# A change to a kernel

A Trainium2 kernel in raw Bass. Each change is traced through the code before it is run; then its result is given, and at the end why.

## The inputs

From the reference program:

~~~python
kernel_name = 'mk_lm_tower_d2_tok_ids768_r4_c98f64'
~~~

The reference program's inputs, by name, type and shape:

~~~text
x: int32 [8, 256]
mask_BS_i1_0: int32 [8, 256]
L0_tok_emb_word: float32 [8000, 192]
L0_tok_emb_pos: float32 [1024, 192]
L0_tok_emb_ln_s: float32 [192]
L0_tok_emb_ln_b: float32 [192]
L0_tok_Wq: float32 [4, 192, 192]
L0_tok_bq: float32 [4, 192]
L0_tok_Wk: float32 [4, 192, 192]
L0_tok_bk: float32 [4, 192]
L0_tok_Wv: float32 [4, 192, 192]
L0_tok_bv: float32 [4, 192]
L0_tok_Wo: float32 [4, 192, 192]
L0_tok_bo: float32 [4, 192]
L0_tok_ln1_s: float32 [4, 192]
L0_tok_ln1_b: float32 [4, 192]
L0_tok_W1: float32 [4, 192, 768]
L0_tok_b1: float32 [4, 768]
L0_tok_W2: float32 [4, 768, 192]
L0_tok_b2: float32 [4, 192]
L0_tok_ln2_s: float32 [4, 192]
L0_tok_ln2_b: float32 [4, 192]
L0_attn_W_qkv: float32 [192, 576]
L0_attn_W_proj: float32 [192, 192]
L0_attn_b_proj: float32 [192]
L0_attn_temp: float32 [8, 1, 1]
L0_ffn_Wg: float32 [192, 4]
L0_ffn_bg: float32 [4]
L0_ffn_W1: float32 [4, 192, 768]
L0_ffn_b1: float32 [4, 768]
L0_ffn_W2: float32 [4, 768, 192]
L0_ffn_b2: float32 [4, 192]
L1_attn_Wqkv: float32 [192, 576]
L1_attn_Wproj: float32 [192, 192]
L1_attn_bproj: float32 [192]
L1_ffn_W1: float32 [8, 768, 192]
L1_ffn_b1: float32 [8, 768]
L1_ffn_W2: float32 [8, 192, 768]
L1_ffn_b2: float32 [8, 192]
L1_ffn_Wr1: float32 [192, 192]
L1_ffn_br1: float32 [192]
L1_ffn_Wr2: float32 [8, 192]
L1_ffn_br2: float32 [8]
~~~

## The kernel

This version passes the check below. Parts that the changes do not touch are left out, as marked.

~~~python
from contextlib import ExitStack
import numpy as np
import concourse.bass as bass
from concourse import mybir
ALU = mybir.AluOpType
ACT = mybir.ActivationFunctionType
F32, F32R = mybir.dt.float32, mybir.dt.float32r
F16, BF16, I32 = mybir.dt.float16, mybir.dt.bfloat16, mybir.dt.int32
U32 = mybir.dt.uint32
AX = mybir.AxisListType
P = 128
B, S, D, FF = 8, 256, 192, 768
NT = B * S // P
NG, GT = 4, 4
GW = GT * P
D2 = D - P
LAYERS, HEADS, DH, WIN = 4, 12, 16, 64
FC = FF // P
VOCAB = 8000
SEG = 960
NEG_IN = -2.0 ** 100
NEG_OUT = -3e38
PAIRS_G = 24
PAIRS = NG * PAIRS_G
PROBS = 6
XC_H, XC_D = 8, 24
class Sig:
    AHEAD = 32
    def __init__(self, ctx, nc, name, per=0, base=None):
        self.sem, self.per = ctx.enter_context(nc.semaphore(name)), per
        self.base = self.AHEAD if base is None else base
    def start(self, eng):
        eng.sem_inc(self.sem, self.base)
    def at(self, turn, n):
        return self.base + turn * self.per + n
class Chain:
    def __init__(self, ctx, nc, eng, name, alone=None):
        self.alone = alone
        self.eng, self.sem, self.n, self.turn, self.stride, self.base = (
            eng, ctx.enter_context(nc.semaphore(name)), 0, 0, 0, 0)
    def mark(self, ins):
        ins.then_inc(self.sem, 1)
        self.n += 1
        return self.n
    def done(self, n):
        self.eng.wait_ge(self.sem, self.base + self.turn * self.stride + n)
        if self.alone:
            self.alone(self.eng)
    def link(self, ins):
        self.done(self.mark(ins))
    def enter(self, turn, stride):
        self.base, self.n, self.turn, self.stride = self.base + self.n, 0, turn, stride
    def round_up(self):
        assert 0 < self.n < self.stride, self.n
        self.done(self.n)
        self.eng.sem_inc(self.sem, self.stride - self.n)
    def leave(self, turns):
        self.base, self.n, self.turn, self.stride = self.base + turns * self.stride, 0, 0, 0
def build_tower(nc, a, out, stop=None):
    ctx = ExitStack()
    with ctx:
        def sb(name, shape, dt=F32):
            return ctx.enter_context(nc.sbuf_tensor(name, shape, dt))
        def sig(name, per=0, base=None):
            return Sig(ctx, nc, name, per, base)
        ident = sb("ident", [P, P])
        lo_rows = sb("lo_rows", [P, 1])
# ... lines 68 to 73 left out
        hb = sb("hb", [P, NT, D])
        xx = sb("xx", [P, 3, NT * P], F32R)
        qs = sb("qs", [P, 2, 3, GW], F32R)
        kh = sb("kh", [P, 2, 3, GW], F32R)
# ... lines 78 to 94 left out
        raw = sb("raw", [P, 2, SEG])
        wa = [sb(f"wa_{n}", [P, SEG], F32R) for n in ("hi", "lo", "second", "second_lo")]
        wb = [sb(f"wb_{n}", [P, SEG], F32R) for n in ("hi", "lo", "second", "second_lo")]
        w2 = [sb(f"w2_{j}", [P, FC, D]) for j in range(2)]
        fbuf = sb("fbuf", [P, 4, GW])
        bqk = sb("bqk", [P, 6])
        b1 = [sb(f"b1_{j}", [P, FC]) for j in range(2)]
        row_bv, row_bo = sb("row_bv", [P, D]), sb("row_bo", [P, D])
        row_b2 = [sb(f"row_b2_{j}", [P, D]) for j in range(2)]
        ln_s, ln_b = sb("ln_s", [P, 2, D]), sb("ln_b", [P, 2, D])
        tok = sb("tok", [P, NT], I32)
        tokf = qf[:, 0, 0:2 * NT].rearrange("p (a n) -> p a n", a=2)
        toku = sb("toku", [P, NT], U32)
        xc_temp = sb("xc_temp", [P, 2])
        room = v3[:, :, :, :, :, :].rearrange("p a b c d e -> p (a b c d e)").bitcast(F32)
        def over(n, *dims):
            nonlocal room
            got, room = room[:, 0:n], room[:, n:]
            return got.rearrange(*dims[:1], **dims[1]) if dims else got
        xc_mask = over(2 * 96, "p (s n) -> p s n", dict(s=2))
        xc_wp = over(2 * D, "p (s n) -> p s n", dict(s=2))
        xc_one = over(96)
        xc_nh = over(4)
        xc_norm = over(2 * 4, "p (s n) -> p s n", dict(s=2))
        xc_s = over(4 * 96, "p (a s n) -> p a s n", dict(a=2, s=2))
        xc_small = over(8, "p (s n) -> p s n", dict(s=4))
        xc_at = over(2 * 96, "p (s n) -> p s n", dict(s=2))
        prefer = sb("prefer", [P, 8])
        gt = [qf[:, 0, j * 8 * NT:(j + 1) * 8 * NT].rearrange("p (t n) -> p t n", n=8) for j in range(3)]
        gm = [qf[:, 0, (24 + j) * NT:(25 + j) * NT] for j in range(3)]
        gate = qf[:, 1, 0:8 * NT].rearrange("p (t n) -> p t n", n=8)
        row_bg, row_br2 = sb("row_bg", [P, 4]), sb("row_br2", [P, 8])
        br1 = sb("br1", [P, 2])
        wr2 = sb("wr2", [P, 2, 8])
        bank = [ctx.enter_context(nc.psum_tensor(f"bank{i}", [P, 512], F32)) for i in range(8)]
        BX, BS, BM, BT, BV, BU, BY = [0, 1], [0, 1, 2], [3, 4, 5], [4, 5], [6, 7], [2, 3], [4, 5, 6, 7]
        BO = [2, 3, 4, 5]
        L = LAYERS
        const_in = sig("const_in", base=0)
        tok_in = sig("tok_in", base=0)
        gathered = sig("gathered", base=0)
        tok_ok = sig("tok_ok", base=0)
        zeroed = sig("zeroed", base=0)
        mask_in, mask_ok = sig("mask_in", base=0), sig("mask_ok", base=0)
        rows_x = sig("rows_x", per=16 * 3, base=0)
        rows_bo = sig("rows_bo", per=16, base=0)
        rows_y = sig("rows_y", per=16 * 8, base=0)
        wa_ready, wb_ready = sig("wa_ready", per=1, base=0), sig("wb_ready", per=1, base=0)
        h_ready = sig("h_ready", per=2 * NT, base=NT)
        hb_ready = sig("hb_ready", per=2 * NT, base=NT)
        mv_ready = sig("mv_ready", per=2 * NG, base=NG)
        rstd_ready = sig("rstd_ready", per=2 * NG, base=NG)
        xt_done = sig("xt_done", per=3 * NT)
        xh_ready = sig("xh_ready", per=3 * NT)
        xx_ready = sig("xx_ready", per=3 * NT)
        proj_done = sig("proj_done", per=10 * NG)
        qf_ready = sig("qf_ready", per=6 * NG)
        qk_ready = sig("qk_ready", per=6 * NG)
        vf_ready = sig("vf_ready", per=4 * NG)
        v3_ready = sig("v3_ready", per=4 * NG)
        s_done = sig("s_done", per=2 * PAIRS)
        max_ready = sig("max_ready", per=2 * PAIRS)
        exp_done = sig("exp_done", per=2 * PAIRS)
        pad_ready = sig("pad_ready", per=NT)
        t_done = sig("t_done", per=PAIRS)
        hi_ready, lo_ready = sig("hi_ready", per=PAIRS), sig("lo_ready", per=PAIRS)
        pv_done = sig("pv_done", per=PAIRS)
        att_ready = sig("att_ready", per=NT)
        o_done = sig("o_done", per=NT)
        o_read = sig("o_read", per=NT)
        u_done = sig("u_done", per=NG * FC)
        f_ready = sig("f_ready", per=NG * FC)
        y_done = sig("y_done", per=NG * FC)
        y_read = sig("y_read", per=NT)
        out_done = sig("out_done", base=0)
        passed = {nc.vector.engine: sig("vector_passed", base=0), nc.gpsimd.engine: sig("pool_passed", base=0)}
        tok_hidden = (u_done, f_ready, y_done, y_read)
        xn_ready = sig("xn_ready")
        xc_qk_done, xc_v_done = sig("xc_qk_done"), sig("xc_v_done")
        xc_qk_ready, xc_v_ready = sig("xc_qk_ready"), sig("xc_v_ready")
        xc_gram_done, xc_norm_ready, xc_pow_ready = sig("xc_gram_done"), sig("xc_norm_ready"), sig("xc_pow_ready")
        xc_s_ready, xc_e_ready, xc_p_ready = sig("xc_s_ready"), sig("xc_e_ready"), sig("xc_p_ready")
        xc_k_ready, xc_kt_done = sig("xc_k_ready"), sig("xc_kt_done")
        xc_pt_done, xc_pt_ready = sig("xc_pt_done"), sig("xc_pt_ready")
        xc_y_done, xc_y_ready = sig("xc_y_done"), sig("xc_y_ready")
        xc_o_done, xc_o_ready = sig("xc_o_done"), sig("xc_o_ready")
        gates_done, gates_ready = sig("gates_done"), sig("gates_ready")
        r_done, r_ready = sig("router_hidden_done"), sig("router_hidden_ready")
        g2_done, g2_max, g2_exp = sig("router_done"), sig("router_max"), sig("router_exp")
        aux_in = sig("aux_in", base=0)
        seg_q_in, seg_q_ready = sig("att1_segment_in", base=0), sig("att1_segment_ready")
        sum_ready = sig("sum_ready")
        moe = []
        for m, name in enumerate(("moe0", "moe1")):
            moe.append(dict(
                hidden=(sig(name + "_u_done", per=NG * FC), sig(name + "_f_ready", per=NG * FC),
                        sig(name + "_y_done", per=NG * FC), sig(name + "_y_read", per=NT)),
                seg_in=sig(name + "_segment_in", per=16 * 4, base=0),
                seg_ready=sig(name + "_segment_ready", per=1)))
        block = ctx.enter_context(nc.Block())
        def alone(eng):
            eng.sem_inc(passed[eng.engine].sem, 1)
        def pe_transpose(pe, it, k, t, src, ready, turn, n):
            pe.wait_ge(ready.sem, ready.at(turn, n))
            pe.wait_ge(xx_ready.sem, xx_ready.at(it, k * NT + t - 1))
            for c in range(2):
                last = nc.tensor.transpose(bank[BX[t % 2]][:, c * P:c * P + P],
                                           src[:, t, c * P:c * P + P], ident[:, :])
            last.then_inc(xt_done.sem, 1)
        def pe_features(o, w, c0, g):
            tk, c = slice(g * GW, g * GW + GW), slice(c0, c0 + P)
            hi, lo, second, second_lo = w
            nc.tensor.matmul(o, hi[:, c], xx[:, 0, tk], start=True, stop=False)
            nc.tensor.matmul(o, hi[:, c], xx[:, 2, tk], start=False, stop=False)
            nc.tensor.matmul(o, lo[:, c], xx[:, 0, tk], start=False, stop=False)
            nc.tensor.matmul(o, second[:, c], xx[:, 1, tk], start=False, stop=False)
            return nc.tensor.matmul(o, second_lo[0:D2, c], xx[0:D2, 1, tk], start=False, stop=True)
        def pe_tokens(o, w, c0, n, t):
            tk, c = slice(t * P, t * P + P), slice(c0, c0 + n)
            hi, lo, second, second_lo = w
            nc.tensor.matmul(o, xx[:, 0, tk], hi[:, c], start=True, stop=False)
            nc.tensor.matmul(o, xx[:, 0, tk], lo[:, c], start=False, stop=False)
            nc.tensor.matmul(o, xx[:, 2, tk], hi[:, c], start=False, stop=False)
            nc.tensor.matmul(o, xx[:, 1, tk], second[:, c], start=False, stop=False)
            return nc.tensor.matmul(o, xx[0:D2, 1, tk], second_lo[0:D2, c], start=False, stop=True)
        def projection_at(g, i):
            return bank[BM[i % 3 if g == 0 else 0]]
        def pe_qkv(pe, it, g, i, wa):
            n = 10 * g + i
            proj_read(pe, it, n - (3 if g == 0 else 1))
            o = projection_at(g, i)
            if i < 6:
                last = pe_features(o[:, :], wa, i * P, g)
            else:
                last = pe_tokens(o[:, 0:D], wa, FF, D, GT * g + i - 6)
            last.then_inc(proj_done.sem, 1)
        def proj_read(pe, it, n):
            g, i = n // 10, n % 10
            if n < 0:
                return
            if i < 6:
                pe.wait_ge(qk_ready.sem, qk_ready.at(it, 6 * g + i + 1))
            else:
                pe.wait_ge(vf_ready.sem, vf_ready.at(it, 4 * g + i - 6 + 1))
        def where(u):
            return u // (2 * HEADS), u // HEADS % 2, u % HEADS
        def keys(qt, banded):
            return slice(qt * WIN, qt * WIN + D) if banded else slice(0, S)
        def scores_at(u, n):
            return bank[BS[u % 3]][:, 0:n]
        def beside(tile, xx=None):
            steps = {i: (lambda i=i: (tile(GT + 2 * i), tile(GT + 2 * i + 1))) for i in range((NT - GT) // 2)}
            steps["xx"] = xx
            return steps
        def next_projection(p):
            g, k = p // PAIRS_G + 1, p % PAIRS_G
            if g < NG and k % 2 == 1 and k < 20:
                return g, k // 2
            return None
        def pe_scores(pe, it, u, banded):
            b, qt, hd = where(u)
            g, r, s0 = b // 2, 32 * (hd % 4), (b % 2) * S
            pe.wait_ge(exp_done.sem, exp_done.at(it, u - 2))
            pe.wait_ge(qk_ready.sem, qk_ready.at(it, 6 * g + 6))
            ks = keys(qt, banded)
            q = qs[r:r + 32, g % 2, hd // 4, s0 + qt * P:s0 + qt * P + P]
            o = scores_at(u, ks.stop - ks.start)
            nc.tensor.matmul(o, q, kh[r:r + 32, g % 2, hd // 4, s0 + ks.start:s0 + ks.stop],
                             start=True, stop=False)
            nc.tensor.matmul(o, q, kl[r:r + 32, g % 2, hd // 4, s0 + ks.start:s0 + ks.stop],
                             start=False, stop=True).then_inc(s_done.sem, 1)
        def pe_turn_probs(pe, it, p):
            pe.wait_ge(exp_done.sem, exp_done.at(it, 2 * p + 2))
            pe.wait_ge(lo_ready.sem, lo_ready.at(it, p - 1))
            for e in range(2):
                _, qt, hd = where(2 * p + e)
                for c in range(2):
                    last = nc.tensor.transpose(bank[BT[p % 2]][:, (2 * e + c) * P:(2 * e + c) * P + P],
                                               prob[:, qt, hd % PROBS, c * P:c * P + P], ident[:, :])
            last.then_inc(t_done.sem, 1)
        def pe_values(pe, it, p):
# ... lines 276 to 280 left out
            for e in range(2):
                hd = (2 * p + e) % HEADS
                o = bank[BV[qt]]
                for c in range(2):
                    w = slice((2 * e + c) * P, (2 * e + c) * P + P)
                    v = v3[:, (b // 2) % 2, 2 * (b % 2) + c, hd, :, :].rearrange("p a d -> p (a d)")
                    o2, o1 = o[:, hd * 32:hd * 32 + 32], o[:, hd * 32 + DH:hd * 32 + 32]
                    nc.tensor.matmul(o2, pth[:, p % 3, w], v[:, 0:32], start=(c == 0), stop=False)
                    nc.tensor.matmul(o1, pth[:, p % 3, w], v[:, 32:48], start=False, stop=False)
                    last = nc.tensor.matmul(o2, ptl[:, p % 2, w], v[:, 0:32], start=False, stop=(c == 1))
            last.then_inc(pv_done.sem, 1)
        def pe_attention(pe, it, banded, w, before):
            for i in range(10):
                pe_qkv(pe, it, 0, i, w)
                if i in before:
                    before[i]()
            pe.wait_ge(xx_ready.sem, xx_ready.at(*before["xx"](NT)))
            for p in range(PAIRS + 4):
                if p < PAIRS:
# ... lines 300 to 310 left out
        def pe_out(pe, it, w, c0, g, xt):
            for t in range(GT * g, GT * g + GT):
                pe.wait_ge(xx_ready.sem, xx_ready.at(*xt(t)))
                pe.wait_ge(o_read.sem, o_read.at(it, t - 3))
                pe_tokens(bank[BO[t % 4]][:, 0:D], w, c0, D, t).then_inc(o_done.sem, 1)
# ... lines 316 to 335 left out
        def act_split(act, it, k, t):
            act.wait_ge(xt_done.sem, xt_done.at(it, k * NT + t + 1))
            nc.scalar.activation(xx[:, 0:2, t * P:t * P + P],
                                 bank[BX[t % 2]][:, 0:2 * P].rearrange("p (a n) -> p a n", a=2),
                                 ACT.Copy).then_inc(xh_ready.sem, 1)
# ... lines 341 to 370 left out
        def act_hi(act, it, p):
            act.wait_ge(t_done.sem, t_done.at(it, p + 1))
            act.wait_ge(pv_done.sem, pv_done.at(it, p - 2))
            nc.scalar.activation(pth[:, p % 3, :], bank[BT[p % 2]][:, :], ACT.Copy).then_inc(hi_ready.sem, 1)
# ... lines 375 to 404 left out
        def dve_split(dve, it, k, t):
            dve.wait_ge(xh_ready.sem, xh_ready.at(it, k * NT + t + 1))
            ps, tk = bank[BX[t % 2]], slice(t * P, t * P + P)
            nc.vector.tensor_tensor(xx[:, 2, tk], ps[:, 0:P], xx[:, 0, tk].bitcast(F32), ALU.subtract)
            nc.vector.scalar_tensor_tensor(xx[:, 1, tk], in0=xx[:, 1, tk].bitcast(F32), scalar=lo_rows[:, :],
                                           in1=ps[:, P:2 * P], op0=ALU.mult, op1=ALU.add)\
                .then_inc(xx_ready.sem, 1)
        def dve_qk(dve, it, g, i):
            n, s = 6 * g + i, i % 3
            dve.wait_ge(qf_ready.sem, qf_ready.at(it, n + 1))
            if i < 3:
                q = qs[:, g % 2, s, :]
                nc.vector.scalar_tensor_tensor(q, in0=q.bitcast(F32), scalar=lo_rows_q[:, :],
                                               in1=qf[:, n % 2, :], op0=ALU.mult, op1=ALU.add)\
                    .then_inc(qk_ready.sem, 1)
            else:
                nc.vector.tensor_tensor(kl[:, g % 2, s, :], qf[:, n % 2, :],
                                        kh[:, g % 2, s, :].bitcast(F32), ALU.subtract)\
                    .then_inc(qk_ready.sem, 1)
        def dve_v(dve, it, g, i, banded):
            n = 4 * g + i
            dve.wait_ge(proj_done.sem, proj_done.at(it, 10 * g + 6 + i + 1))
            dve.wait_ge(v3_ready.sem, v3_ready.at(it, n - 3))
            o = projection_at(g, 6 + i)[:, 0:D]
            if banded:
                nc.vector.tensor_tensor(vf[:, i, :], o, row_bv[:, :], ALU.add).then_inc(vf_ready.sem, 1)
            else:
                nc.vector.tensor_copy(vf[:, i, :], o).then_inc(vf_ready.sem, 1)
        def dve_max(dve, it, u, banded):
# ... lines 434 to 443 left out
            else:
                nc.vector.tensor_reduce(m, scores_at(u, S), AX.X, ALU.max, negate=True).then_inc(max_ready.sem, 1)
        def dve_lo(dve, it, p):
            dve.wait_ge(hi_ready.sem, hi_ready.at(it, p + 1))
            dve.wait_ge(pv_done.sem, pv_done.at(it, p - 1))
            nc.vector.tensor_tensor(ptl[:, p % 2, :], bank[BT[p % 2]][:, :], pth[:, p % 3, :], ALU.subtract)\
                .then_inc(lo_ready.sem, 1)
# ... lines 451 to 494 left out
        def dve_residual(dve, ch, it, half, g, hb_n=None):
            for t in range(GT * g, GT * g + GT):
                dve.wait_ge(hb_ready.sem, hb_ready.at(it, (half - 1) * NT + t + 1 if hb_n is None else hb_n + t))
                if half == 0:
                    dve.wait_ge(o_done.sem, o_done.at(it, t + 1))
                    ps, read = bank[BO[t % 4]], o_read
                else:
                    dve.wait_ge(y_done.sem, y_done.at(it, FC * (g + 1)))
                    ps, read = bank[BY[t % 4]], y_read
                nc.vector.tensor_tensor(h[:, t, 0:D], ps[:, 0:D], hb[:, t, :], ALU.add)\
                    .then_inc(read.sem, 1)
# ... lines 506 to 518 left out
        def dve_normalise(dve, ch, it, n, g):
            dve.wait_ge(rstd_ready.sem, rstd_ready.at(it, n))
            for t in range(GT * g, GT * g + GT):
                for dst, src in ((slice(0, D), slice(0, D)), (slice(D, 256), slice(P, D))):
                    last = nc.vector.tensor_scalar(xn[:, t, dst], h[:, t, src], mv[:, t, 0:1],
                                                   rstd[:, t, 1:2], ALU.subtract, ALU.mult)
                last.then_inc(xn_ready.sem, 1)
        def dve_norm_in(dve, ch, it, half, turn):
            for g in range(NG + 1):
                if g < NG:
                    dve_stats(dve, ch, it, half, g, None)
                if g:
                    dve_normalise(dve, ch, it, half * NG + g, g - 1)
            if turn is not None:
                for t in range(NT):
                    dve_split(dve, it, turn, t)
# ... lines 535 to 549 left out
        def pool_rstd(pool, ch, it, n, g, eps):
            pool.wait_ge(mv_ready.sem, mv_ready.at(it, n))
            alone(pool)
            t = slice(GT * g, GT * g + GT)
            ch.link(nc.gpsimd.tensor_scalar(rstd[:, t, 0], mv[:, t, 1], eps, None, ALU.add))
            nc.gpsimd.tensor_tensor(rstd[:, t, 1], rstd[:, t, 0], neg_half[:, :], ALU.pow)\
                .then_inc(rstd_ready.sem, 1)
        def pool_hb(pool, it, n0, g, row):
            for t in range(GT * g, GT * g + GT):
                pool.wait_ge(h_ready.sem, h_ready.at(it, n0 + t + 1))
                nc.gpsimd.tensor_tensor(hb[:, t, :], h[:, t, 0:D], row[:, :], ALU.add)\
                    .then_inc(hb_ready.sem, 1)
        def pool_weights(ch, w, c1):
            hi, lo, second, second_lo = w
            ch.mark(nc.gpsimd.tensor_copy(hi[:, 0:c1], raw[:, 0, 0:c1]))
            c = ch.mark(nc.gpsimd.tensor_copy(second[:, 0:c1], raw[:, 1, 0:c1]))
            ch.done(c)
            nc.gpsimd.tensor_tensor(lo[:, 0:c1], raw[:, 0, 0:c1], hi[:, 0:c1].bitcast(F32), ALU.subtract)
            return nc.gpsimd.tensor_tensor(second_lo[0:D2, 0:c1], raw[0:D2, 1, 0:c1],
                                           second[0:D2, 0:c1].bitcast(F32), ALU.subtract)
        def pool_v(pool, ch, it, g):
            for i in range(4):
                n = 4 * g + i
                pool.wait_ge(vf_ready.sem, vf_ready.at(it, n + 1))
                if i == 0:
                    pool.wait_ge(pv_done.sem, pv_done.at(it, PAIRS_G * (g - 1)))
                alone(pool)
                v = [v3[:, g % 2, i, :, a, :] for a in range(3)]
                x = vf[:, i, :].rearrange("p (h d) -> p h d", d=DH)
                r = [vr[:, a, :].rearrange("p (h d) -> p h d", d=DH) for a in range(2)]
                ch.link(nc.gpsimd.tensor_copy(v[0], x))
                ch.link(nc.gpsimd.tensor_tensor(r[0], x, v[0], ALU.subtract))
                ch.link(nc.gpsimd.tensor_copy(v[1], r[0]))
                nc.gpsimd.tensor_tensor(v[2], r[0], v[1], ALU.subtract).then_inc(v3_ready.sem, 1)
                pool.wait_ge(v3_ready.sem, v3_ready.at(it, n + 1))
        NB = B
        qkt = lambda b, i: fbuf[:, 2 * (b % 2) + i, 0:2 * D]
        sqt = lambda i: qf[:, i, 0:2 * D]
        vt = lambda b: prob[0:96, b % 2, 0:2, :]
        yt = lambda b: prob[0:96, b % 2, 2:4, :]
        def pe_xc_front(pe, b):
            for i in range(2):
                t = 2 * b + i
                pe.wait_ge(xc_qk_ready.sem, xc_qk_ready.at(0, 2 * (b - 1) + i + 1))
                pe_tokens(bank[3 + i][:, 0:2 * D], wa, 0, 2 * D, t).then_inc(xc_qk_done.sem, 1)
            pe.wait_ge(xc_v_ready.sem, xc_v_ready.at(0, b))
            for s in range(2):
                tk, c = slice(b * S, b * S + S), slice(2 * D + 96 * s, 2 * D + 96 * s + 96)
                o = bank[5][0:96, s * S:s * S + S]
                hi, lo, second, second_lo = wa
                nc.tensor.matmul(o, hi[:, c], xx[:, 0, tk], start=True, stop=False)
                nc.tensor.matmul(o, hi[:, c], xx[:, 2, tk], start=False, stop=False)
                nc.tensor.matmul(o, lo[:, c], xx[:, 0, tk], start=False, stop=False)
                nc.tensor.matmul(o, second[:, c], xx[:, 1, tk], start=False, stop=False)
                last = nc.tensor.matmul(o, second_lo[0:D2, c], xx[0:D2, 1, tk], start=False, stop=True)
            last.then_inc(xc_v_done.sem, 1)
        def pe_xc_gram(pe, b):
            pe.wait_ge(xc_qk_ready.sem, xc_qk_ready.at(0, 2 * b + 2))
            pe.wait_ge(xc_norm_ready.sem, xc_norm_ready.at(0, b - 1))
            pe.wait_ge(xc_s_ready.sem, xc_s_ready.at(0, b - 1))
            o = bank[6 + b % 2]
            for s in range(2):
                c = slice(96 * s, 96 * s + 96)
                ck = slice(D + 96 * s, D + 96 * s + 96)
                for i in range(2):
                    nc.tensor.matmul(o[0:96, c], qkt(b, i)[:, ck], qkt(b, i)[:, c], start=(i == 0), stop=(i == 1))
                for at, cols in ((D + s, ck), (D + 2 + s, c)):
                    for i in range(2):
                        last = nc.tensor.matmul(o[0:96, at:at + 1], sqt(i)[:, cols], xc_one[:, 0:1],
                                                start=(i == 0), stop=(i == 1))
            last.then_inc(xc_gram_done.sem, 1)
        def pe_xc_turn(pe, b):
            pe.wait_ge(xc_k_ready.sem, xc_k_ready.at(0, b + 1))
            for s in range(2):
                last = nc.tensor.transpose(bank[6 + b % 2][0:96, 256 + 96 * s:256 + 96 * s + 96],
                                           xc_s[0:96, 1, s, :], ident[0:96, 0:96])
            last.then_inc(xc_kt_done.sem, 1)
        def pe_xc_back(pe, b):
            pe.wait_ge(xc_p_ready.sem, xc_p_ready.at(0, b + 1))
            pe.wait_ge(xc_pt_ready.sem, xc_pt_ready.at(0, b))
            for s in range(2):
                last = nc.tensor.transpose(bank[0][0:96, 96 * s:96 * s + 96], xc_s[0:96, 0, s, :],
                                           ident[0:96, 0:96])
            last.then_inc(xc_pt_done.sem, 1)
            pe.wait_ge(xc_pt_ready.sem, xc_pt_ready.at(0, b + 1))
            pe.wait_ge(xc_v_ready.sem, xc_v_ready.at(0, b + 1))
            pe.wait_ge(xc_y_ready.sem, xc_y_ready.at(0, b))
            for s in range(2):
                last = nc.tensor.matmul(bank[1][0:96, s * S:s * S + S], xc_at[0:96, s, :], vt(b)[:, s, :],
                                        start=True, stop=True)
            last.then_inc(xc_y_done.sem, 1)
            pe.wait_ge(xc_y_ready.sem, xc_y_ready.at(0, b + 1))
# ... lines 642 to 647 left out
        def act_xc_front(act, b):
            for i in range(2):
                act.wait_ge(xc_qk_done.sem, xc_qk_done.at(0, 2 * b + i + 1))
                act.wait_ge(xc_gram_done.sem, xc_gram_done.at(0, b))
                nc.scalar.activation(sqt(i), bank[3 + i][:, 0:2 * D], ACT.Square)
                nc.scalar.activation(qkt(b, i), bank[3 + i][:, 0:2 * D], ACT.Copy).then_inc(xc_qk_ready.sem, 1)
            act.wait_ge(xc_v_done.sem, xc_v_done.at(0, b + 1))
            act.wait_ge(xc_y_done.sem, xc_y_done.at(0, b - 1))
            nc.scalar.activation(vt(b), bank[5][0:96, :].rearrange("p (s n) -> p s n", s=2), ACT.Copy)\
                .then_inc(xc_v_ready.sem, 1)
        def act_xc_exp(act, b):
            act.wait_ge(xc_s_ready.sem, xc_s_ready.at(0, b + 1))
            act.wait_ge(xc_p_ready.sem, xc_p_ready.at(0, b))
            for s in range(2):
                last = nc.scalar.activation(xc_s[0:96, 1, s, :], xc_s[0:96, 0, s, :], ACT.Exp,
                                            bias=xc_small[0:96, 1, s:s + 1],
                                            accum_out=xc_small[0:96, 2, s:s + 1])
            last.then_inc(xc_e_ready.sem, 1)
        def act_xc_back(act, b):
            act.wait_ge(xc_y_done.sem, xc_y_done.at(0, b + 1))
            act.wait_ge(xc_o_done.sem, xc_o_done.at(0, b - 1))
            nc.scalar.activation(yt(b), bank[1][0:96, :].rearrange("p (s n) -> p s n", s=2), ACT.Copy)\
                .then_inc(xc_y_ready.sem, 1)
        def dve_xc_logits(dve, ch, b):
# ... lines 672 to 686 left out
            ch.link(nc.vector.tensor_tensor(xc_s[0:96, 0, :, :], xc_s[0:96, 0, :, :], xc_mask[0:96, :, :], ALU.add))
            nc.vector.tensor_reduce(xc_small[0:96, 1, :], xc_s[0:96, 0, :, :], AX.X, ALU.max, negate=True)\
                .then_inc(xc_s_ready.sem, 1)
        def dve_xc_probs(dve, ch, b):
            dve.wait_ge(xc_e_ready.sem, xc_e_ready.at(0, b + 1))
            ch.link(nc.vector.reciprocal(xc_small[0:96, 3, :], xc_small[0:96, 2, :]))
            nc.vector.tensor_tensor(xc_s[0:96, 0, :, :], xc_s[0:96, 1, :, :],
                                    xc_small[0:96, 3, :].unsqueeze(2).to_broadcast([96, 2, 96]), ALU.mult)\
                .then_inc(xc_p_ready.sem, 1)
            dve.wait_ge(xc_pt_done.sem, xc_pt_done.at(0, b + 1))
            dve.wait_ge(xc_y_done.sem, xc_y_done.at(0, b))
            nc.vector.tensor_copy(xc_at[0:96, :, :], bank[0][0:96, 0:D].rearrange("p (s n) -> p s n", s=2))\
                .then_inc(xc_pt_ready.sem, 1)
        def dve_xc_out(dve, b):
            dve.wait_ge(xc_o_done.sem, xc_o_done.at(0, b + 1))
            for i in range(2):
                t = 2 * b + i
                dve.wait_ge(hb_ready.sem, hb_ready.at(LAYERS, t + 1 - NT))
                nc.vector.tensor_tensor(h[:, t, 0:D], bank[2][:, i * D:i * D + D], hb[:, t, :], ALU.add)\
                    .then_inc(xc_o_ready.sem, 1)
        def buffers(j):
            return (wb if j == 0 else wa), w2[j], b1[j], row_b2[j]
        def dve_first(ch, dst, src, n):
            bc = lambda m: m[:, :].unsqueeze(2).to_broadcast([P, NT, n])
            ch.link(nc.vector.tensor_reduce(gm[0][:, :], src, AX.X, ALU.max))
            ch.link(nc.vector.tensor_tensor(gt[1][:, :, 0:n], src, bc(gm[0]), ALU.is_equal))
            ch.link(nc.vector.tensor_tensor(gt[1][:, :, 0:n], gt[1][:, :, 0:n],
                                            prefer[:, 0:n].unsqueeze(1).to_broadcast([P, NT, n]), ALU.mult))
            ch.link(nc.vector.tensor_reduce(gm[1][:, :], gt[1][:, :, 0:n], AX.X, ALU.max))
            ch.link(nc.vector.tensor_tensor(dst, gt[1][:, :, 0:n], bc(gm[1]), ALU.is_equal))
# ... lines 717 to 744 left out
        def pe_experts(pe, m, n):
            with pe.Fori(0, n // 2) as it:
                for j in range(2):
                    e = 2 * it + j
                    w, w2j, _, _ = buffers(j)
                    pe.wait_ge(moe[m]["seg_ready"].sem, moe[m]["seg_ready"].at(e, 1))
                    pe_hidden(pe, e, None, w, w2j, moe[m]["hidden"], {})
        def act_experts(act, m, n, func):
            with act.Fori(0, n // 2) as it:
                for j in range(2):
                    act_hidden(act, 2 * it + j, None, buffers(j)[2], moe[m]["hidden"], func)
# ... lines 756 to 778 left out
        def _(sp):
# ... lines 780 to 790 left out
            def load_x(it):
                sp.dma_start(raw[:, :, :], a["seg_a"][it, :, :, :]).then_inc(rows_x.sem, 16)
                sp.dma_start(row_bv[:, :], a["bv"][it, :, :].to_broadcast([P, D])).then_inc(rows_x.sem, 16)
                sp.dma_start(bqk[:, :], a["bqk"][it, :, :]).then_inc(rows_x.sem, 16)
# ... lines 795 to 809 left out
                sp.wait_ge(vf_ready.sem, vf_ready.at(it, 4 * NG))
                sp.wait_ge(qf_ready.sem, qf_ready.at(it, 6 * NG))
                load_x(it + 1)
            sp.wait_ge(wa_ready.sem, wa_ready.at(L, 1))
            sp.wait_ge(h_ready.sem, h_ready.at(L, 0))
            for dst, src in ((xc_temp[:, :], "xc_temp"), (xc_mask[:, :, :], "xc_mask"), (xc_wp[:, :, :], "xc_wp"),
                             (prefer[:, :], "prefer"), (br1[:, :], "br1"), (wr2[:, :, :], "wr2"),
                             (row_bg[:, :], "bg"), (row_br2[:, :], "br2")):
                if src in ("bg", "br2"):
                    src = a[src].unsqueeze(0).to_broadcast([P, dst.shape[1]])
                else:
                    src = a[src]
                sp.dma_start(dst, src).then_inc(aux_in.sem, 16)
            sp_experts(sp, 0, 4, ("e0_seg", "e0_w2", "e0_b1", "e0_b2"))
            sp.wait_ge(moe[0]["seg_ready"].sem, moe[0]["seg_ready"].at(0, 4))
            sp.dma_start(raw[:, :, :], a["seg_q"]).then_inc(seg_q_in.sem, 16)
            sp.wait_ge(seg_q_ready.sem, seg_q_ready.at(0, 1))
            sp.dma_start(raw[:, :, 0:D], a["seg_p"]).then_inc(seg_q_in.sem, 16)
            sp.wait_ge(hb_ready.sem, hb_ready.at(L, 0))
            sp.dma_start(row_bo[:, :], a["bproj"].unsqueeze(0).to_broadcast([P, D])).then_inc(rows_bo.sem, 16)
            sp.wait_ge(seg_q_ready.sem, seg_q_ready.at(0, 2))
            sp.wait_ge(sum_ready.sem, sum_ready.at(0, 1))
            sp_experts(sp, 1, 8, ("e1_seg", "e1_w2", "e1_b1", "e1_b2"))
            sp.wait_ge(sum_ready.sem, sum_ready.at(0, 2))
            if stop is None:
                sp.dma_start(out.rearrange("(t p) d -> p t d", p=P), h[:, :, 0:D]).then_inc(out_done.sem, 16)
                sp.wait_ge(out_done.sem, 16)
            if stop == "tok":
                sp.wait_ge(h_ready.sem, h_ready.at(L, 0))
                sp.dma_start(out.rearrange("(t p) d -> p t d", p=P), h[:, :, 0:D]).then_inc(out_done.sem, 16)
                sp.wait_ge(out_done.sem, 16)
        @block.gpsimd
        def _(pool):
            ch = Chain(ctx, nc, pool, "pool_order", alone)
            for s in (v3_ready, moe[0]["seg_ready"], moe[1]["seg_ready"], xc_pow_ready, seg_q_ready):
                s.start(pool)
            nc.gpsimd.memset(neg_half[:, :], -0.5)
            nc.gpsimd.memset(prob[:, 0, :, D:2 * P], 0.0)
            nc.gpsimd.memset(prob[:, 1, :, 0:WIN], 0.0).then_inc(zeroed.sem, 1)
            pool.wait_ge(zeroed.sem, 1)
            pool.wait_ge(tok_ok.sem, 1)
            for t in range(NT):
                pool.indirect_dma_start(out=h[:, t, 0:D], out_offset=None, in_=a["L0_tok_emb_word"],
                                        in_offset=bass.IndirectOffsetOnAxis(ap=toku[:, t:t + 1], axis=0))\
                    .then_inc(gathered.sem, 16)
            pool.wait_ge(rows_x.sem, 48)
            pool_weights(ch, wa, SEG).then_inc(wa_ready.sem, 1)
            pool.wait_ge(rows_bo.sem, 16)
            for g in range(NG + 1):
                if g < NG:
                    pool_rstd(pool, ch, 0, g + 1 - NG, g, 1e-12)
                if g:
                    if g == 1:
                        pool.wait_ge(mask_ok.sem, 1)
                    pool_hb(pool, 0, -NT, g - 1, row_bo)
            with pool.Fori(0, L) as it:
                ch.enter(it, 128)
                pool_v(pool, ch, it, 0)
                pool_v(pool, ch, it, 1)
                pool.wait_ge(rows_y.sem, rows_y.at(it, 16 * 8))
                alone(pool)
                pool_weights(ch, wb, SEG).then_inc(wb_ready.sem, 1)
                pool_v(pool, ch, it, 2)
                pool_v(pool, ch, it, 3)
                pool.wait_ge(rows_x.sem, rows_x.at(it + 1, 48))
                alone(pool)
                pool_weights(ch, wa, SEG).then_inc(wa_ready.sem, 1)
                for g in range(NG + 1):
                    if g < NG:
                        pool_rstd(pool, ch, it, g + 1, g, 1e-12)
                    if g:
                        pool_hb(pool, it, 0, g - 1, row_b2[0])
                pool.wait_ge(rows_bo.sem, rows_bo.at(it + 1, 16))
                for g in range(NG + 1):
                    if g < NG:
# ... lines 885 to 888 left out
            ch.leave(L)
            nc.gpsimd.memset(xc_nh[:, :], -0.5)
            nc.gpsimd.memset(xc_one[:, :], 1.0).then_inc(zeroed.sem, 1)
            pool.wait_ge(zeroed.sem, 2)
            for g in range(NG):
                pool_rstd(pool, ch, L, g + 1, g, 1e-5)
            for b in range(B):
                pool.wait_ge(xc_norm_ready.sem, xc_norm_ready.at(0, b + 1))
                pool.wait_ge(xc_s_ready.sem, xc_s_ready.at(0, b))
                nc.gpsimd.tensor_tensor(xc_norm[0:96, 1, :], xc_norm[0:96, 0, :], xc_nh[0:96, :], ALU.pow)\
                    .then_inc(xc_pow_ready.sem, 1)
            for g in range(NG):
# ... lines 901 to 904 left out
            pool.wait_ge(moe[0]["hidden"][0].sem, moe[0]["hidden"][0].at(2, NG * FC))
            pool_weights(ch, wb, SEG).then_inc(seg_q_ready.sem, 1)
            pool.wait_ge(seg_q_in.sem, seg_q_in.at(0, 32))
            pool.wait_ge(moe[0]["hidden"][0].sem, moe[0]["hidden"][0].at(3, NG * FC))
            pool_weights(ch, wa, D).then_inc(seg_q_ready.sem, 1)
            pool.wait_ge(rows_bo.sem, rows_bo.at(L + 1, 16))
            pool.wait_ge(sum_ready.sem, sum_ready.at(0, 1))
            for t in range(NT):
                nc.gpsimd.tensor_tensor(hb[:, t, :], h[:, t, 0:D], row_bo[:, :], ALU.add).then_inc(hb_ready.sem, 1)
            for g in range(NG):
                pool_rstd(pool, ch, L + 1, g + 1, g, 1e-5)
# ... lines 916 to 922 left out
        def _(act):
# ... lines 924 to 927 left out
            with act.Fori(0, L) as it:
                for t in range(GT):
                    act_split(act, it, 0, t)
                act_attention(act, it, True, beside(lambda t: act_split(act, it, 0, t)))
                for t in range(NT):
                    act_split(act, it, 1, t)
                act_hidden(act, it, 2, b1[0], tok_hidden, ACT.Gelu)
            for t in range(NT):
                act_split(act, L, 0, t)
            for b in range(B + 1):
                if b < B:
                    act_xc_front(act, b)
                if b:
                    act_xc_exp(act, b - 1)
                    act_xc_back(act, b - 1)
            for t in range(NT):
                act_split(act, L, 1, t)
            act_experts(act, 0, 4, ACT.Gelu)
            for t in range(GT):
                act_split(act, L, 2, t)
            act_attention(act, L, False, beside(lambda t: act_split(act, L, 2, t)))
            for t in range(NT):
                act_split(act, L + 1, 0, t)
            for t in range(NT):
                act_split(act, L + 1, 1, t)
            for g in range(NG):
                for s in range(2):
                    act.wait_ge(r_done.sem, r_done.at(0, 2 * g + s + 1))
                    act.wait_ge(g2_done.sem, g2_done.at(0, GT * (g - 1)))
                    m = P if s == 0 else D2
                    nc.scalar.activation(fbuf[0:m, 2 * (g % 2) + s, :], bank[BU[s]][0:m, :], ACT.Relu,
                                         bias=br1[0:m, s:s + 1]).then_inc(r_ready.sem, 1)
            act.wait_ge(g2_max.sem, g2_max.at(0, 1))
            nc.scalar.activation(gt[2][:, :, :], gt[2][:, :, :], ACT.Exp).then_inc(g2_exp.sem, 1)
            act_experts(act, 1, 8, ACT.Relu)
        @block.vector
        def _(dve):
            ch = Chain(ctx, nc, dve, "dve_order")
            for s in (xx_ready, qk_ready, vf_ready, max_ready, lo_ready, att_ready, o_read, y_read,
                      moe[0]["hidden"][3], moe[1]["hidden"][3], xn_ready, xc_norm_ready, xc_k_ready, xc_s_ready, xc_p_ready,
                      xc_pt_ready, xc_o_ready, gates_ready, g2_max, sum_ready):
                s.start(dve)
            dve.wait_ge(tok_in.sem, 16)
            ch.link(nc.vector.tensor_copy(tokf[:, 0, :], tok[:, :]))
            ch.link(nc.vector.tensor_scalar(tokf[:, 1, :], tokf[:, 0, :], 0.0, float(VOCAB), ALU.is_lt, ALU.mult))
            ch.link(nc.vector.tensor_tensor(tokf[:, 0, :], tokf[:, 0, :], tokf[:, 1, :], ALU.add))
            ch.link(nc.vector.tensor_scalar(tokf[:, 1, :], tokf[:, 0, :], 0.0, float(VOCAB - 1), ALU.max, ALU.min))
            nc.vector.tensor_copy(toku[:, :], tokf[:, 1, :]).then_inc(tok_ok.sem, 1)
            dve.wait_ge(mask_in.sem, 32)
            km = xn[:, 8:16, :]
            ch.link(nc.vector.tensor_copy(km, xn[:, 0:8, :].bitcast(I32)))
            ch.link(nc.vector.tensor_scalar(xn[:, 0:8, :], km, 0.0, -1.0, ALU.is_gt, ALU.add))
            ch.link(nc.vector.tensor_scalar(km, xn[:, 0:8, :], -NEG_IN, None, ALU.mult))
            for t in range(NT):
                qt = t % 2
                last = nc.vector.tensor_tensor(mask[:, t, :], hb[:, 4 + qt, :],
                                               km[:, t // 2, qt * WIN:qt * WIN + D], ALU.min)
                ch.mark(last)
            ch.done(ch.n)
            dve.wait_ge(const_in.sem, 16 * 8)
            dve.wait_ge(gathered.sem, 16 * NT)
            for t in range(NT):
                ch.mark(nc.vector.tensor_tensor(h[:, t, 0:D], h[:, t, 0:D], hb[:, t % 2, :], ALU.add))
            ch.done(ch.n)
            dve.sem_inc(mask_ok.sem, 1)
            for g in range(NG + 1):
                if g < NG:
                    dve_stats(dve, ch, 0, 0, g, None)
                if g:
                    dve_affine(dve, ch, 0, 0, g - 1, 1)
            with dve.Fori(0, L) as it:
                ch.enter(it, 512)
                for t in range(GT):
                    dve_split(dve, it, 0, t)
                dve_attention(dve, ch, it, True, beside(lambda t: dve_split(dve, it, 0, t)))
                dve.wait_ge(rows_y.sem, rows_y.at(it, 16 * 8))
                for g in range(NG + 2):
                    if g < NG:
                        for t in range(GT * g, GT * g + GT):
                            dve_split(dve, it, 1, t)
# ... lines 1008 to 1041 left out
            for t in range(GT):
                dve_split(dve, L, 2, t)
            dve_attention(dve, ch, L, False, beside(lambda t: dve_split(dve, L, 2, t)))
            for g in range(NG + 1):
                if g < NG:
                    for t in range(GT * g, GT * g + GT):
                        dve_split(dve, L + 1, 0, t)
                if g:
                    dve_residual(dve, ch, L, 0, g - 1, 1)
            dve.wait_ge(o_read.sem, o_read.at(L, NT))
            dve_norm_in(dve, ch, L + 1, 1, 1)
            dve.wait_ge(g2_done.sem, g2_done.at(0, NT))
            ch.link(nc.vector.tensor_tensor(gt[0][:, :, :], bank[4][:, 0:8 * NT].rearrange("p (t n) -> p t n", n=8),
                                            row_br2[:, :].unsqueeze(1).to_broadcast([P, NT, 8]), ALU.add))
            dve_first(ch, gate[:, :, :], gt[0][:, :, :], 8)
            nc.vector.tensor_tensor(gt[2][:, :, :], gt[0][:, :, :],
                                    gm[0][:, :].unsqueeze(2).to_broadcast([P, NT, 8]), ALU.subtract)\
                .then_inc(g2_max.sem, 1)
            ch.link(nc.vector.scalar_tensor_tensor(gt[0][:, :, :], in0=gate[:, :, :], scalar=NEG_OUT,
                                                   in1=gt[0][:, :, :], op0=ALU.mult, op1=ALU.add))
            dve_first(ch, gt[1][:, :, :], gt[0][:, :, :], 8)
            ch.link(nc.vector.tensor_tensor(gate[:, :, :], gate[:, :, :], gt[1][:, :, :], ALU.add))
            dve.wait_ge(g2_exp.sem, g2_exp.at(0, 1))
            ch.link(nc.vector.tensor_tensor(gt[0][:, :, :], gate[:, :, :], gt[2][:, :, :], ALU.mult))
            ch.link(nc.vector.tensor_reduce(gm[0][:, :], gt[0][:, :, :], AX.X, ALU.add))
            ch.link(nc.vector.reciprocal(gm[1][:, :], gm[0][:, :]))
            ch.link(nc.vector.tensor_tensor(gate[:, :, :], gt[0][:, :, :],
                                            gm[1][:, :].unsqueeze(2).to_broadcast([P, NT, 8]), ALU.mult))
            dve_experts(dve, ch, 1, 8)
            dve.sem_inc(sum_ready.sem, 1)
        @block.tensor
        def _(pe):
            for s in (xt_done, proj_done, s_done, t_done, pv_done, o_done, u_done, y_done, moe[0]["hidden"][0],
                      moe[0]["hidden"][2], moe[1]["hidden"][0], moe[1]["hidden"][2], xc_qk_done, xc_v_done,
                      xc_gram_done, xc_kt_done, xc_pt_done, xc_y_done, xc_o_done, gates_done, r_done, g2_done):
                s.start(pe)
            pe.wait_ge(const_in.sem, 16 * 8)
            pe.wait_ge(zeroed.sem, 1)
            with pe.Fori(0, L) as it:
                for t in range(GT):
                    pe_transpose(pe, it, 0, t, h, h_ready, it, t + 1 - NT)
                pe.wait_ge(wa_ready.sem, wa_ready.at(it, 1))
                pe.wait_ge(xx_ready.sem, xx_ready.at(it, GT))
                pe_attention(pe, it, True, wa, beside(
                    lambda t: pe_transpose(pe, it, 0, t, h, h_ready, it, t + 1 - NT), lambda n: (it, n)))
                pe.wait_ge(wb_ready.sem, wb_ready.at(it, 1))
                for g in range(NG + 1):
                    if g < NG:
                        for t in range(GT * g, GT * g + GT):
                            pe_transpose(pe, it, 1, t, xn, att_ready, it, t + 1)
                    if g:
                        pe_out(pe, it, wb, 0, g - 1, lambda t: (it, NT + t + 1))
                for t in range(2 * GT):
                    pe_transpose(pe, it, 2, t, h, h_ready, it, t + 1)
                def later(g):
                    for t in range(GT * g, GT * g + GT):
                        pe_transpose(pe, it, 2, t, h, h_ready, it, t + 1)
                pe_hidden(pe, it, 2, wb, w2[0], tok_hidden, {2: lambda: later(2), 4: lambda: later(3)})
            for t in range(NT):
                pe_transpose(pe, L, 0, t, xn, xn_ready, 0, t + 1)
            pe.wait_ge(wa_ready.sem, wa_ready.at(L, 1))
            pe.wait_ge(xx_ready.sem, xx_ready.at(L, NT))
            pe.wait_ge(aux_in.sem, 16 * 8)
            pe.wait_ge(zeroed.sem, 2)
            for b in range(B + 1):
                if b < B:
                    pe_xc_front(pe, b)
                    pe_xc_gram(pe, b)
                if b:
                    pe_xc_back(pe, b - 1)
                if b < B:
                    pe_xc_turn(pe, b)
            for t in range(NT):
                pe_transpose(pe, L, 1, t, xn, xn_ready, 0, NT + t + 1)
            pe.wait_ge(xx_ready.sem, xx_ready.at(L, 2 * NT))
            for t in range(NT):
                last = pe_tokens(bank[2][:, 4 * t:4 * t + 4], wa, 3 * D, 4, t)
            last.then_inc(gates_done.sem, 1)
            pe.wait_ge(gates_ready.sem, gates_ready.at(0, 1))
# ... lines 1121 to 1124 left out
            pe.wait_ge(xx_ready.sem, xx_ready.at(L, 2 * NT + GT))
            pe_attention(pe, L, False, wb, beside(
                lambda t: pe_transpose(pe, L, 2, t, xn, xn_ready, 0, 2 * NT + t + 1), lambda n: (L, 2 * NT + n)))
            pe.wait_ge(seg_q_ready.sem, seg_q_ready.at(0, 2))
            for g in range(NG + 1):
# ... lines 1130 to 1132 left out
                if g:
                    pe_out(pe, L, wa, 0, g - 1, lambda t: (L + 1, t + 1))
            for t in range(NT):
                pe_transpose(pe, L + 1, 1, t, xn, xn_ready, 0, 3 * NT + t + 1)
            pe.wait_ge(moe[1]["seg_ready"].sem, moe[1]["seg_ready"].at(0, 1))
            pe.wait_ge(xx_ready.sem, xx_ready.at(L + 1, 2 * NT))
            for g in range(NG + 1):
                if g < NG:
                    for s in range(2):
                        pe.wait_ge(r_ready.sem, r_ready.at(0, 2 * (g - 1) + s + 1))
                        pe_features(bank[BU[s]][:, :], wb, s * P, g).then_inc(r_done.sem, 1)
                if g:
                    pe.wait_ge(r_ready.sem, r_ready.at(0, 2 * g))
                    for t in range(GT * (g - 1), GT * g):
                        tk = slice(t % GT * P, t % GT * P + P)
                        f = 2 * ((g - 1) % 2)
                        o = bank[4][:, 8 * t:8 * t + 8]
                        nc.tensor.matmul(o, fbuf[:, f, tk], wr2[:, 0, :], start=True, stop=False)
                        nc.tensor.matmul(o, fbuf[0:D2, f + 1, tk], wr2[0:D2, 1, :], start=False, stop=True)\
                            .then_inc(g2_done.sem, 1)
            pe.wait_ge(g2_max.sem, g2_max.at(0, 1))
            pe_experts(pe, 1, 8)
def pack_segment(*parts):
    w = np.concatenate(parts, axis=-1)
    w = np.concatenate([w, np.zeros(w.shape[:-1] + (SEG - w.shape[-1],), w.dtype)], axis=-1)
    return np.stack([w[..., :P, :], np.concatenate([w[..., P:, :], w[..., P:, :]], axis=-2)], axis=-2)
def pack_heads(w):
    w = w.reshape(w.shape[:-1] + (HEADS, 1, DH))
    return np.concatenate([w, w], axis=-2).reshape(w.shape[:-3] + (HEADS * 2 * DH,))
def lay_out(i):
    n = {k: np.asarray(v) for k, v in i.items()}
# ... lines 1164 to 1204 left out
    o["prefer"] = np.tile(np.arange(8, 0, -1, dtype=np.float32), (P, 1))
    two = lambda w: np.stack([w[:P], np.concatenate([w[P:], np.zeros((P - D2,) + w.shape[1:], w.dtype)])], 1)
    o["br1"] = two(n["L1_ffn_br1"])
    o["wr2"] = two(n["L1_ffn_Wr2"].T)
# ... lines 1209 to 1222 left out
    o["bproj"] = n["L1_attn_bproj"]
    return {k: np.ascontiguousarray(v) for k, v in o.items()}
def kernel(**inputs):
    import concourse.bacc as bacc
    from concourse.bass_utils import run_bass_kernel_spmd
    nc = bacc.Bacc("TRN2", target_bir_lowering=False, num_devices=1)
    arrays, args = {}, {}
    for name, v in lay_out(inputs).items():
        arrays[f"in_{name}"] = v
        args[name] = nc.dram_tensor(f"in_{name}", v.shape, mybir.dt.from_np(v.dtype), kind="ExternalInput").ap()
    out = nc.dram_tensor("out_0", (NT * P, D), F32, kind="ExternalOutput").ap()
    build_tower(nc, args, out)
    r = run_bass_kernel_spmd(nc, [arrays], core_ids=[0])
    return r.results[0]["out_0"].reshape(B, S, D)
~~~

## The check

Each version is built for the chip and then run in the instruction-level simulator with its race detector on. The run must end, and the outputs must be finite and agree with the reference within bounds. A version can fail by a data race, a semaphore race, a deadlock, NaN or inf, wrong values, a read of memory that it has not written, or a refusal by the build. The simulator fills memory that was never written with NaN and refuses most reads of bytes that still belong to an earlier tile.

## Change 1, to the kernel above

~~~diff
--- before.py
+++ after.py
@@ -135,6 +135,7 @@
         gathered = sig("gathered", base=0)
         tok_ok = sig("tok_ok", base=0)
         zeroed = sig("zeroed", base=0)
+        padded = sig("weight_rows_padded", base=0)
         mask_in, mask_ok = sig("mask_in", base=0), sig("mask_ok", base=0)
         rows_x = sig("rows_x", per=16 * 3, base=0)
         rows_bo = sig("rows_bo", per=16, base=0)
@@ -208,7 +209,7 @@
             nc.tensor.matmul(o, hi[:, c], xx[:, 2, tk], start=False, stop=False)
             nc.tensor.matmul(o, lo[:, c], xx[:, 0, tk], start=False, stop=False)
             nc.tensor.matmul(o, second[:, c], xx[:, 1, tk], start=False, stop=False)
-            return nc.tensor.matmul(o, second_lo[0:D2, c], xx[0:D2, 1, tk], start=False, stop=True)
+            return nc.tensor.matmul(o, second_lo[:, c], xx[:, 1, tk], start=False, stop=True)
         def pe_tokens(o, w, c0, n, t):
             tk, c = slice(t * P, t * P + P), slice(c0, c0 + n)
             hi, lo, second, second_lo = w
@@ -216,7 +217,7 @@
             nc.tensor.matmul(o, xx[:, 0, tk], lo[:, c], start=False, stop=False)
             nc.tensor.matmul(o, xx[:, 2, tk], hi[:, c], start=False, stop=False)
             nc.tensor.matmul(o, xx[:, 1, tk], second[:, c], start=False, stop=False)
-            return nc.tensor.matmul(o, xx[0:D2, 1, tk], second_lo[0:D2, c], start=False, stop=True)
+            return nc.tensor.matmul(o, xx[:, 1, tk], second_lo[:, c], start=False, stop=True)
         def projection_at(g, i):
             return bank[BM[i % 3 if g == 0 else 0]]
         def pe_qkv(pe, it, g, i, wa):
@@ -601,7 +602,7 @@
                 nc.tensor.matmul(o, hi[:, c], xx[:, 2, tk], start=False, stop=False)
                 nc.tensor.matmul(o, lo[:, c], xx[:, 0, tk], start=False, stop=False)
                 nc.tensor.matmul(o, second[:, c], xx[:, 1, tk], start=False, stop=False)
-                last = nc.tensor.matmul(o, second_lo[0:D2, c], xx[0:D2, 1, tk], start=False, stop=True)
+                last = nc.tensor.matmul(o, second_lo[:, c], xx[:, 1, tk], start=False, stop=True)
             last.then_inc(xc_v_done.sem, 1)
         def pe_xc_gram(pe, b):
             pe.wait_ge(xc_qk_ready.sem, xc_qk_ready.at(0, 2 * b + 2))
@@ -967,6 +968,8 @@
                       moe[0]["hidden"][3], moe[1]["hidden"][3], xn_ready, xc_norm_ready, xc_k_ready, xc_s_ready, xc_p_ready,
                       xc_pt_ready, xc_o_ready, gates_ready, g2_max, sum_ready):
                 s.start(dve)
+            nc.vector.memset(wa[3][D2:P, :].bitcast(F32), 0.0)
+            nc.vector.memset(wb[3][D2:P, :].bitcast(F32), 0.0).then_inc(padded.sem, 1)
             dve.wait_ge(tok_in.sem, 16)
             ch.link(nc.vector.tensor_copy(tokf[:, 0, :], tok[:, :]))
             ch.link(nc.vector.tensor_scalar(tokf[:, 1, :], tokf[:, 0, :], 0.0, float(VOCAB), ALU.is_lt, ALU.mult))
@@ -1077,6 +1080,7 @@
                 s.start(pe)
             pe.wait_ge(const_in.sem, 16 * 8)
             pe.wait_ge(zeroed.sem, 1)
+            pe.wait_ge(padded.sem, 1)
             with pe.Fori(0, L) as it:
                 for t in range(GT):
                     pe_transpose(pe, it, 0, t, h, h_ready, it, t + 1 - NT)
~~~

### Trace

1. Hunks in order.
   - `padded` is a new semaphore with base 0.
   - `pe_features`, `pe_tokens` and the v loop of `pe_xc_front` have their fifth matmul widened from partitions 0..63 (`D2 = 192 - 128 = 64`) to 0..127, on `second_lo` and on `xx[:, 1, tk]`.
   - The vector block gains two memsets, on partitions 64..127 of `wa[3]` and `wb[3]` (960 columns each). The second one increments `padded`.
   - The tensor block waits for `padded` >= 1 before its `Fori`.

2. Shapes. In `pe_features` the stationary operand goes from [64, 128] to [128, 128] and the moving one from [64, 512] to [128, 512]. In `pe_tokens` the stationary is [128, 128] and the moving is [128, n], with n = 192, 384 or 4 in the printed calls. Contraction sizes match at 128. Outputs keep their shape: 512 fp32 is 2 KiB, one bank, and 384 fits. In `pe_xc_front` the stationary is [128, 96], the moving [128, 256] and the output `bank[5][0:96, ...]`. All three shapes hold.

3. Who writes the new rows of `second_lo`? `pool_weights` writes `second_lo[0:D2, 0:c1]`, so rows 64..127 get nothing from it. `wa[3]` and `wb[3]` are the `second_lo` entries of the two lists, in the unpack order hi, lo, second, second_lo. The memsets cover [64:128, 0:960] of both, so every column up to SEG is written. The largest printed slices end at 768 + 192 = 960 for attention and 3 * 192 + 4 = 580 for the gates.

4. Could a later weight load overwrite the zeros? Turns 0, 1, ..., 11 of `pool_weights` for wa and wb write only rows 0..63 of this buffer, and so does the later `pool_weights(ch, wa, D)`. The zeros persist. `pool_experts` is partly left out, so its exact calls are not decided here.

5. Are rows 64..127 of `xx[:, 1, tk]` written and finite? `act_split` writes `xx[:, 0:2, ...]` on all partitions. `dve_split` then writes `xx[:, 1, tk]` on all partitions before incrementing `xx_ready`. The fourth matmul, `second[:, c], xx[:, 1, tk]`, already reads all 128 rows under the same waits. A finite value times zero adds zero, so rows 64..127 leave the sum unchanged.

6. Is the first read ordered after both memsets? Only the wb memset increments `padded`; the wa memset precedes it on the same Vector queue. The Trainium skill's ScalarE/VectorE queue description (PSUM page) gives strict FIFO for this engine, and the increment fires when the second memset completes. PE waits for 1, the total ever added, before turn 0. The loop has no later wait on `padded`, so it needs no new increment.

7. Can Vector and Pool collide on these buffers? Pool writes partitions 0..63 of `second_lo`, Vector 64..127, so the bytes are disjoint. Pool's `SEG` columns make no difference to that. No printed DMA touches wa or wb.

8. Deadlock? The memsets sit after the `s.start(dve)` calls and before `dve.wait_ge(tok_in.sem, 16)`, and they wait for nothing. PE reaches 1 on every schedule. The following `tensor_copy` into `tokf` touches qf, a different tensor, so it has no dependence on the memsets.

9. Semaphore clash? `padded` has one increment and one waiter. The printed list holds roughly a hundred semaphores, below the 256 on the core, of which some are reserved. It is a fresh name, not shared with `pad_ready`.

10. Memset legality. A Vector write to SBUF, 64 partitions starting at 64, fp32, aligned. `.bitcast(F32)` keeps the 4-byte width. Could fp32-typed bytes be refused as an F32R matmul operand? The other producers of these lists write with F32R typing (`tensor_copy(second[:, 0:c1], ...)`), while the memset is typed F32. Zero has the same bits either way, so values are exact. The Trainium skill does not say that a build demands a rounding producer, so this remains the open risk.

11. PSUM flags: `start` and `stop` keep their values, and each output keeps its partitions and columns. A wider contraction changes only the array rows used, so the zero region is the same.

12. Weighing. The riskiest access is the first `second_lo[:, c]` read of rows 64..127. It is closed by the memsets and `pe.wait_ge(padded.sem, 1)`. No printed line produces a race, stale data or a changed value. The remaining doubt is the F32 typing of the memset. The forecast is a pass.

Verdict before the run: it passes the check (chance of passing: 66 in 100).

### Result

The version passed the check. It also gave the right result on a Trainium2 chip.

## Why change 1 passed

A near version failed with a data race:

~~~text
RaceCondition: Serialization hazard (Pool instruction with Q7 core 4 writing SBUF partitions 64-79 then Pool instruction with Q7 core 0 writing SBUF partitions 64-79): the earlier instruction is Pool instruction #5 and engine Pool is only synchronized with Pool instructions through #4 when the current instruction issues; two Q7 cores both reading, or both writing, the same 16 SBUF partitions at the same time can corrupt data and hang the Pool engine (seen on trn2 hardware). Make the Pool engine wait for the earlier instruction's completion before it issues the current one.
Earlier instruction:
[cut]
~~~

From that version to this one:

~~~diff
--- before.py
+++ after.py
@@ -136,4 +136,5 @@
         tok_ok = sig("tok_ok", base=0)
         zeroed = sig("zeroed", base=0)
+        padded = sig("weight_rows_padded", base=0)
         mask_in, mask_ok = sig("mask_in", base=0), sig("mask_ok", base=0)
         rows_x = sig("rows_x", per=16 * 3, base=0)
@@ -845,6 +846,4 @@
                 s.start(pool)
             nc.gpsimd.memset(neg_half[:, :], -0.5)
-            nc.gpsimd.memset(wa[3][D2:P, :].bitcast(F32), 0.0)
-            nc.gpsimd.memset(wb[3][D2:P, :].bitcast(F32), 0.0)
             nc.gpsimd.memset(prob[:, 0, :, D:2 * P], 0.0)
             nc.gpsimd.memset(prob[:, 1, :, 0:WIN], 0.0).then_inc(zeroed.sem, 1)
@@ -970,4 +969,6 @@
                       xc_pt_ready, xc_o_ready, gates_ready, g2_max, sum_ready):
                 s.start(dve)
+            nc.vector.memset(wa[3][D2:P, :].bitcast(F32), 0.0)
+            nc.vector.memset(wb[3][D2:P, :].bitcast(F32), 0.0).then_inc(padded.sem, 1)
             dve.wait_ge(tok_in.sem, 16)
             ch.link(nc.vector.tensor_copy(tokf[:, 0, :], tok[:, :]))
@@ -1080,4 +1081,5 @@
             pe.wait_ge(const_in.sem, 16 * 8)
             pe.wait_ge(zeroed.sem, 1)
+            pe.wait_ge(padded.sem, 1)
             with pe.Fori(0, L) as it:
                 for t in range(GT):
~~~

The widened matmuls read partitions 64 to 127 of `second_lo`, which `pool_weights` never writes (`second_lo[0:D2, 0:c1]`). Two Vector memsets zero them, and `pe.wait_ge(padded.sem, 1)` holds PE until the second completes. Rows 64 to 127 of `xx[:, 1, tk]` are already written and finite, so their products are zero.

The easiest place to break was the engine of those memsets. The near version issued them on Pool, straight after `nc.gpsimd.memset(neg_half[:, :], -0.5)`, with no wait. By the message, cores count from the operand's start: core 4 of an instruction starting at partition 0 and core 0 of one starting at 64 both serve partitions 64-79. The pair is likely the `neg_half` memset and the `wa[3]` memset. The message is cut and does not name them. The tensors differ; the shared partitions suffice.

Moving both memsets to Vector removes the start-64 Pool instructions. The printed Pool compute operands then start at partition 0, so each core keeps its own partitions. The deciding rule comes from the message. The simulator passed and the chip result was right; a chip run of the near version is not run.

The trace in hindsight. Steps 3, 5 and 6 decided it: the zeros are written, their partners are finite, and PE waits. Step 4 is false in "Turns 0, 1, ..., 11": `LAYERS` is 4 and the loops are `Fori(0, L)`, so the turns are 0 to 3; 12 is `HEADS`. Its conclusion stands. Step 7 checked bytes between Vector and Pool but never asked why the memsets are not on Pool, the near version's fault. Step 6 leans on FIFO order for the first memset's completion; the race detector accepted it. Step 10's open doubt is settled: the build took the F32-typed memset as an F32R operand's source, and the chip result was right. Step 4 calls `pool_experts` "partly left out", but no printed line defines or calls it, so its loads stayed undecided.

To carry over. When a change adds writes to part of the partitions, check that the new rows are zeroed and waited for, and if the writer is Pool, compare its start partition with unwaited Pool neighbours, even on different tensors.
